# A change to a kernel

A Trainium2 kernel in raw Bass. Each change is traced through the code before it is run; then its result is given, and at the end why.

## The inputs

From the reference program:

~~~python
kernel_name = 'mk_flamingo_gated_d2_seqx_r2_d0c4ad'
~~~

The reference program's inputs, by name, type and shape:

~~~text
x: float32 [4, 1024, 1024]
ctx_2048: float32 [4, 1024, 1024]
g_xattn: float32 [2]
g_ffn: float32 [2]
L0_ffn_weight: float32 [1024, 1024]
L0_ffn_norm_weight: float32 [1024]
L1_ffn_router_w: float32 [1024, 8]
L1_ffn_Wa: float32 [8, 1024, 128]
L1_ffn_Wb: float32 [8, 128, 1024]
~~~

## The kernel

This version passes the check below. Parts that the changes do not touch are left out, as marked.

~~~python
from contextlib import ExitStack
import concourse.bass as bass
from concourse import mybir
P = 128
B, S, D = 4, 1024, 1024
TILES = B * S // P
PER_BATCH = S // P
KB = D // P
HALF = 512
E, RANK = 8, 128
HEAD_ROWS = 128
FP8_MAX, ACT_EPS, W_EPS = 448.0, 1e-4, 1e-6
LN_EPS, RMS_EPS = 1e-5, 1e-6
QP, SCALE_EPS = 127.0, 1e-5
NORM_EPS = 1e-12
AMP = 256.0
W_AMP = 2.0 ** 15
PROB_AMP = 1024.0
HID_SHRINK = 2.0 ** -12
ROUND_INT = 1.5 * 2.0 ** 23
ROUND_FP8 = 1.5 * 2.0 ** 20
# ... lines 22 to 28 stand in the diff
ACT = mybir.ActivationFunctionType
AX = mybir.AxisListType
# ... lines 31 to 42 stand in the diff
        self.sem, self.per = sem, per
    def at(self, tile, k=None, shift=0):
        return tile * self.per + (self.per * shift + (self.per if k is None else k))
# ... lines 46 to 51 stand in the diff
    def rows(t, tile):
        return t[ds(tile * P, P), :]
    with ExitStack() as stack:
        def sb(name, shape, dt=F32):
            return stack.enter_context(nc.sbuf_tensor(name, shape, dt))
        def signal(name, per=1):
            return Signal(stack.enter_context(nc.semaphore(name)), per)
        def signals(name, n, per=1):
            return [signal(f"{name}{i}", per) for i in range(n)]
        tern = sb("tern", [P, KB, D], F16)
        wa_hi, wa_lo = sb("wa_hi", [P, KB, D], F16), sb("wa_lo", [P, KB, D], F16)
        wb_hi, wb_lo = sb("wb_hi", [P, E, D], F16), sb("wb_lo", [P, E, D], F16)
        probs = sb("probs", [P, 2 * KB * D], F16)
        arena = [probs[:, 0:KB * D], probs[:, KB * D:]] + [sb(f"arena{i}", [P, KB * D], F16) for i in range(2, 4)]
        slot = [sb(f"slot{i}", [P, D]) for i in range(14)]
        gamma_b = sb("gamma_b", [P, D])
        rw_hl = sb("rw_hl", [P, KB, 2 * E], F16)
        gate_in, gate = sb("gate_in", [P, 4]), sb("gate", [P, 4])
        neg_half, neg_one = sb("neg_half", [P, TILES]), sb("neg_one", [P, 1])
        half_pow = sb("half_pow", [P, TILES])
        head_tab = sb("head_tab", [P, TILES, 3])
        row_tab = sb("row_tab", [P, TILES, 2])
        row_ab = sb("row_ab", [P, TILES])
# ... lines 75 to 78 left out
        def small(n=1):
            used[0] += n
            return tiny[:, used[0] - n:used[0]]
# ... lines 82 to 84 left out
        XP = [a2[:, i] for i in range(4)] + [a3[:, i] for i in range(3)]
        XS = a3[:, 3]
        XSTEP, CSTEP = XS.bitcast(BF16)[:, 0:D], slot[3][:].bitcast(BF16)[:, 0:D]
        XC = [slot[i] for i in range(3)]
        SQ, GSQ = slot[4], slot[10]
        XQ = lo_hi(slot[5])
# ... lines 91 to 110 stand in the diff
        cjunk = slot[13][:, HALF + 2 * BK:HALF + 3 * BK]
        cam = slot[13][:, HALF + 3 * BK:HALF + 3 * BK + 2 * PER_BATCH].rearrange("p (b i) -> p b i", b=2)
        diag = slot[13][:, D - 2 * P:D].bitcast(F16).rearrange("p (b n) -> p b n", b=2)
        cham, crh, cbm, crb = small(PER_BATCH), small(PER_BATCH), small(), small()
        cmx, cown, crec, crk = small(), small(), small(), small(2)
        cdq, ct2, cdh, cdl = small(), small(), small(), small()
        ecol = small(B)
        wst, wfin = small(3 * KB), small(4)
        wsum, wmax = small(), small()
# ... lines 120 to 126 stand in the diff
        Y = T3
        Q2, Q2T = lo_hi(slot[7])
        QHL = (lo_hi(slot[8]), lo_hi(slot[9]))
        K2, V2 = ([arena[2][:, (4 * i + 2 * par) * D:(4 * i + 2 * par + 2) * D] for par in range(2)] for i in range(2))
        P2, T42 = [slot[i][:].bitcast(F16) for i in (12, 13)], slot[10][:].bitcast(F16)
# ... lines 132 to 135 left out
        KHL, VHL = [halves(k) for k in K2], [halves(v) for v in V2]
# ... lines 137 to 155 left out
        g_turn, g_spread = accs[0:1, 0, 0:P], accs[:, 1, 0:1]
        def blocks(ap):
            return ap.rearrange("p (k n) -> p k n", k=ap.shape[1] // P)
        def spread(ap, n=P):
# ... lines 160 to 166 stand in the diff
        c_s = signal("c_s", 2)
        x_in, x_st, x_ra, x_rs, x_xc = (signals("x_in", 2, 16), signal("x_st", 3), signal("x_ra"), signal("x_rs"),
# ... lines 169 to 183 stand in the diff
                                           signal("l3_lo"))
        kx_in, k_hi, k_lo, k_turned = signal("kx_in", 16), signal("k_hi"), signal("k_lo"), signal("k_turned", 16)
        s_sc, s_mx, s_nb, s_exp, s_ri = (signal("s_sc", 8), signal("s_mx", 8), signal("s_nb", 8),
                                         signal("s_exp", 8), signal("s_ri", 16))
        s_ph, s_pl, s_pv, s_x3 = signal("s_ph", 8), signal("s_pl", 8), signal("s_pv", 2), signal("s_x3", 2)
# ... lines 189 to 197 left out
        def weight_tile(kind, r):
            if kind == 0:
                return w0[ds(r * P, P), :]
            if kind == 1:
# ... lines 202 to 227 stand in the diff
            sp.dma_start(rw_raw, router_w.rearrange("(k p) e -> p k e", p=P)).then_inc(rw_in.sem, 16)
            def load_x(n):
                after(sp, x_xc, n - 2)
                if n >= X_RING:
                    sp.wait_ge(x1_out.sem, x1_out.at(n - X_RING))
                    sp.wait_ge(e_sq.sem, e_sq.at(n - X_RING))
                sp.dma_start(XP[n % X_RING], rows(x_rows, n)).then_inc(x_in[n % 2].sem, 16)
# ... lines 235 to 250 stand in the diff
                after(sp, mm1, n - 2)
                for i in range(2):
                    sp.dma_start_transpose(blocks(XT[n % 2][i]), XHL[n % 2][i]).then_inc(x_turned[n % 2].sem, 16)
            def turn_w0(r):
                sp.wait_ge(w_tern.sem, w_tern.at(r))
                sp.dma_start_transpose(tern[:, :, r * P:(r + 1) * P], W0T).then_inc(w_turned.sem, 16)
# ... lines 257 to 279 stand in the diff
            sp.wait_ge(w_lo_set.sem, w_lo_set.at(KB - 1))
            sp.dma_start(KX[:], rows(c_rows, 0)).then_inc(kx_in.sem, 16)
            sp.wait_ge(go.sem, 1)
            def load_k(n):
                after(sp, k_lo, n - 1)
                sp.dma_start(KX[:], rows(c_rows, n)).then_inc(kx_in.sem, 16)
# ... lines 286 to 347 left out
            sp.wait_ge(o_out.sem, o_out.at(TILES - 1))
        @block.gpsimd
        def _(pool):
            pool.memset(ident, 0.0).then_inc(ids.sem, 1)
            pool.memset(neg_half[:], -0.5)
            pool.memset(ones, 1.0).then_inc(ids.sem, 1)
            for e in range(E):
# ... lines 355 to 381 stand in the diff
                if n >= 2:
                    pool.wait_ge(x_turned[n % 2].sem, x_turned[n % 2].at(n // 2 - 1))
                pool.tensor_tensor(blocks(XHL[n % 2][1]), blocks(XQ[n % 2]), spread(xdl[:, n % 4]), ALU.mult)\
                    .then_inc(x_lo.sem, 1)
            def x_round(n):
                pool.wait_ge(x_u.sem, x_u.at(n))
                after(pool, x_hi, n - 2)
                after(pool, x_lo, n - 2)
                pool.tensor_tensor(XQ[n % 2], XC[n % 3][:], XSTEP, ALU.subtract).then_inc(x_q.sem, 1)
            def c_round(m):
                if m >= PER_BATCH:
                    pool.wait_ge(c_s.sem, c_s.at(m))
                    pool.tensor_tensor(C[m % C_RING], C[m % C_RING], CSTEP, ALU.add).then_inc(c_u.sem, 1)
                pool.wait_ge(c_u.sem, c_u.at(m))
                after(pool, c_fill, m - 2)
                pool.tensor_tensor(CQ[m % 2], C[m % C_RING], CSTEP, ALU.subtract).then_inc(c_q.sem, 1)
            def c_tables(b):
                heads = slice(b * PER_BATCH, (b + 1) * PER_BATCH)
                pool.wait_ge(cf_d.sem, cf_d.at(b, 8))
                pool.tensor_scalar(head_tab[:, heads, 0], crh[:], AMP, 1.0, ALU.mult, ALU.mult).then_inc(cf_tab.sem, 1)
                pool.tensor_scalar(head_tab[:, heads, 1], cham[:], HEAD_ROWS ** -0.5 / (AMP * AMP), 1.0, ALU.mult,
# ... lines 403 to 410 stand in the diff
                pool.tensor_tensor(wab[:], wam[:, 0:1], wam[:, 1:2], ALU.mult).then_inc(wf_pool.sem, 1)
                pool.tensor_scalar(rcol[:], wam[:, 2:3], 1.0 / (AMP * AMP), 1.0, ALU.mult, ALU.mult).then_inc(wf_pool.sem, 1)
                pool.tensor_scalar(wgate[:], wsc[:], gate[:, 2:3], 1.0 / QP, ALU.mult, ALU.mult).then_inc(wf_pool.sem, 1)
# ... lines 414 to 442 stand in the diff
                pool.tensor_scalar(a[:], mv[:, 1:2], LN_EPS, 1.0 / (AMP * AMP), ALU.add, ALU.mult).then_inc(p.sem, 1)
                pool.wait_ge(p.sem, p.at(n, 1))
                pool.tensor_tensor(rs[:], a[:], neg_half[:, 0:1], ALU.pow).then_inc(p.sem, 1)
                pool.wait_ge(p.sem, p.at(n, 2))
                pool.tensor_scalar(nb[:], mv[:, 0:1], rs[:], -1.0, ALU.mult, ALU.mult).then_inc(p.sem, 1)
            def query_low(n):
                pool.wait_ge(l3_hi.sem, l3_hi.at(n))
                pool.tensor_tensor(QHL[n % 2][1], T3[:], QHL[n % 2][0], ALU.subtract).then_inc(l3_lo.sem, 1)
# ... lines 451 to 468 left out
            for n in range(-1, TILES + 1):
# ... lines 470 to 492 left out
                if prev:
                    hidden_low(n - 1, 1)
                if cur:
# ... lines 496 to 507 stand in the diff
                                       scale=factors[:, k:k + 1])
                a.then_inc(sig.sem, 1)
            def centre(n):
                i = n % 2
                act.wait_ge(x_in[i].sem, x_in[i].at(n // 2))
                act.wait_ge(x_st.sem, x_st.at(n))
                after(act, x_q, n - 3)
                act.activation(XC[n % 3][:], XP[n % X_RING], ACT.Identity, bias=xmv[:, i, 0:1], scale=-1.0)\
                   .then_inc(x_xc.sem, 1)
            def x_scale(n):
                act.wait_ge(x_k.sem, x_k.at(n))
# ... lines 519 to 525 stand in the diff
            def c_scale(m):
                b, i = divmod(m, PER_BATCH)
                if i == 0:
                    act.wait_ge(cf_k.sem, cf_k.at(b))
                act.activation(C[m % C_RING], C[m % C_RING], ACT.Identity, scale=crk[:, b % 2:b % 2 + 1])\
                   .then_inc(c_v.sem, 1)
            def c_evict(m):
# ... lines 533 to 536 left out
                for part, (grain, sig) in enumerate(((FILL_HI, c_hi), (FILL_LO, c_lo))):
                    act.activation(w_out[part][b % 2][:, :, :, i * CHUNK:(i + 1) * CHUNK], filled[:, part], ACT.Identity,
                                   scale=1.0 / grain).then_inc(sig.sem, 1)
            def x1_square(n):
                act.wait_ge(e_st.sem, e_st.at(n))
                after(act, e_max, n - 1)
# ... lines 543 to 571 stand in the diff
                act.activation(KHL[n % 2][0], KX[:], ACT.Identity, scale=head_tab[:, n, 0:1]).then_inc(k_hi.sem, 1)
            def exp(n, c):
                act.wait_ge(s_mx.sem, s_mx.at(n, c + 1))
                act.activation(nbias[c % 2][:], nmx[c % 2][:], ACT.Identity, scale=head_tab[:, n, 1:2]).then_inc(s_nb.sem, 1)
# ... lines 576 to 580 left out
                act.activation(PF[c % 2], sc[:, c % 2, :], ACT.Exp, bias=nbias[c % 2][:], scale=head_tab[:, n, 1:2],
                               accum_out=rsum[c % 2][:]).then_inc(s_exp.sem, 1)
# ... lines 583 to 611 left out
            for n in range(-1, TILES + 1):
# ... lines 613 to 648 left out
                if cur:
                    prob_high(n, 6)
                    exp(n, 7)
# ... lines 652 to 658 stand in the diff
                pe.transpose(c_spread, wide, ident).then_inc(cf_spread.sem, 1)
            def fill(m):
                b, i = divmod(m, PER_BATCH)
                pe.wait_ge(c_q.sem, c_q.at(m))
# ... lines 663 to 672 left out
            def product(j, ks):
                w = j // PER_BATCH % 2
                hi, lo = XT[j % 2]
                for k in ks:
                    cols = slice(k * P, (k + 1) * P)
# ... lines 678 to 684 left out
            for j in range(FIRST, TILES):
                if is_x(j):
                    if j % PER_BATCH == 0:
                        pe.wait_ge(c_lo.sem, c_lo.at(j + PER_BATCH - 1))
                    pe.wait_ge(x_turned[j % 2].sem, x_turned[j % 2].at(j // 2))
                    after(pe, e_x1, j - 2)
                    product(j, range(KB // 2))
                if j in TABLE_STEPS:
# ... lines 693 to 698 stand in the diff
                    pe.wait_ge(wf_dve.sem, 8)
                    pe.wait_ge(c_lo.sem, c_lo.at(TILES - 1))
                    pe.transpose(w_spread, wide[0:4, :], ident[0:4, 0:4]).then_inc(wf_pe.sem, 1)
                if is_x(j):
                    product(j, range(KB // 2, KB)).then_inc(mm1.sem, 1)
                if is_c(j + C_FILL):
                    if j + C_FILL == W_TURN_AFTER + 1:
                        pe.wait_ge(wf_dve.sem, 6)
# ... lines 707 to 712 left out
            def three_pass_half(a, h, l_hi, l_lo, r_hi, r_lo, ks=range(KB)):
                cols = slice(h * HALF, (h + 1) * HALF)
# ... lines 715 to 736 left out
            def values(n, h, ks):
# ... lines 738 to 746 left out
                for j in ks:
                    cols = slice(j * P, (j + 1) * P)
# ... lines 749 to 790 left out
            every, early, late = range(KB), range(KB // 2), range(KB // 2, KB)
# ... lines 792 to 826 left out
        def _(dve):
# ... lines 828 to 843 left out
            def x_round_start(n):
                after(dve, x_q, n - 1)
                round_step(XC[n % 3][:], XSTEP, x_v, x_s, n)
                round_add(XC[n % 3][:], XSTEP, x_s, x_u, n)
            def c_round_start(m):
                after(dve, c_q, m - 1)
                round_step(C[m % C_RING], CSTEP, c_v, c_s, m)
                if m < PER_BATCH:
                    round_add(C[m % C_RING], CSTEP, c_s, c_u, m)
# ... lines 853 to 880 stand in the diff
                i = b % 2
                dve.wait_ge(cf_spread.sem, cf_spread.at(b))
                after(dve, cf_tab, b - 1)
                dve.tensor_reduce(csafe.rearrange("p (n k) -> p n k", k=KB),
                                  c_spread.rearrange("p (n h k) -> p n k h", h=2, k=KB), AX.X, ALU.max).then_inc(cf_d.sem, 1)
# ... lines 886 to 916 left out
            def finish_x1(n):
# ... lines 918 to 921 left out
                dve.scalar_tensor_tensor(out=XP[n % X_RING], in0=sc[:, n % 2, :], scalar=ecol[:, b:b + 1], in1=XP[n % X_RING],
                                         op0=ALU.mult, op1=ALU.add, accum_out=esum[:, i:i + 1]).then_inc(e_x1.sem, 1)
                dve.wait_ge(e_x1.sem, e_x1.at(n))
                dve.tensor_scalar(row_tab[:, n, 0:1], esum[:, i:i + 1], -1.0 / D, None, ALU.mult).then_inc(e_st.sem, 1)
            def x1_max(n):
# ... lines 927 to 936 stand in the diff
                dve.tensor_reduce(wfin[:, 0:1], wst[:, 0:KB], AX.X, ALU.add).then_inc(wf_dve.sem, 1)
                dve.tensor_reduce(wfin[:, 1:2], wst[:, KB:2 * KB], AX.X, ALU.max).then_inc(wf_dve.sem, 1)
                dve.tensor_reduce(wfin[:, 2:3], wst[:, 2 * KB:3 * KB], AX.X, ALU.max).then_inc(wf_dve.sem, 1)
                dve.tensor_reduce(wfin[:, 3:4], rw_raw, AX.XY, ALU.max, apply_absolute_value=True)\
                   .then_inc(wf_dve.sem, 1)
            def weight_widest():
                dve.wait_ge(wf_pe.sem, 1)
                dve.tensor_reduce(wmax[0:4, :], w_turn, AX.X, ALU.max).then_inc(wf_dve.sem, 1)
                dve.tensor_reduce(wsum[0:1, :], accs[0:1, 2, 0:P], AX.X, ALU.add).then_inc(wf_dve.sem, 1)
# ... lines 946 to 949 left out
            def weight_factors():
                dve.wait_ge(wf_pe.sem, 2)
                dve.tensor_scalar(wsc[:], w_spread[:, 0:1], 1.0 / (D * D), SCALE_EPS, ALU.mult, ALU.max)
                dve.tensor_scalar(wam[:], w_spread[:, 1:4], TINY, None, ALU.max).then_inc(wf_dve.sem, 1)
                dve.wait_ge(wf_dve.sem, 9)
                dve.reciprocal(winv[:], wsc[:])
                dve.reciprocal(winvs[:], wam[:]).then_inc(wf_dve.sem, 1)
            def router_split():
                dve.wait_ge(wf_pool.sem, 5)
                dve.tensor_scalar(rw_hl[:, :, 0:E], rw_raw, wamp[:, 2:3], None, ALU.mult).then_inc(wf_dve.sem, 1)
                dve.wait_ge(wf_dve.sem, 11)
                dve.scalar_tensor_tensor(out=rw_hl[:, :, E:2 * E], in0=rw_raw, scalar=wamp[:, 2:3],
# ... lines 962 to 980 stand in the diff
            c_factors(0)
            for j in range(FIRST, LAST + 1):
# ... lines 983 to 997 stand in the diff
                if is_c(j + C_ROUND):
# ... lines 999 to 1012 stand in the diff
                if j == PREP:
                    router_split()
# ... lines 1015 to 1021 stand in the diff
            dve.tensor_reduce(gone[0:1, :], g_turn, AX.X, ALU.max).then_inc(g_dve.sem, 1)
            dve.wait_ge(g_dve.sem, 2)
            dve.tensor_scalar(wide[0:1, :], ones[0:1, :], gone[0:1, :], None, ALU.mult).then_inc(g_dve.sem, 1)
            dve.wait_ge(g_pe.sem, 2)
            dve.tensor_scalar(gsc[:], g_spread, SCALE_EPS, None, ALU.max).then_inc(g_dve.sem, 1)
            dve.wait_ge(g_dve.sem, 4)
            dve.reciprocal(ginv[:], gsc[:]).then_inc(g_dve.sem, 1)
            dve.wait_ge(g_dve.sem, 5)
# ... lines 1030 to 1056 left out
            def key_low(n):
                dve.wait_ge(k_hi.sem, k_hi.at(n))
                hi, lo = KHL[n % 2]
# ... lines 1060 to 1068 left out
            def finish_x3(n, h):
                cols = slice(h * HALF, (h + 1) * HALF)
# ... lines 1071 to 1108 left out
            def weigh_hidden(n, h):
                cols = slice(h * HALF, (h + 1) * HALF)
# ... lines 1111 to 1116 left out
            def finish_x4(n, h):
                cols = slice(h * HALF, (h + 1) * HALF)
# ... lines 1119 to 1195 left out
~~~

## The check

Each version is built for the chip and then run in the instruction-level simulator with its race detector on. The run must end, and the outputs must be finite and agree with the reference within bounds. A version can fail by a data race, a semaphore race, a deadlock, NaN or inf, wrong values, a read of memory that it has not written, or a refusal by the build. The simulator fills memory that was never written with NaN and refuses most reads of bytes that still belong to an earlier tile.

## Change 1, to the kernel above

~~~diff
--- before.py
+++ after.py
@@ -22,7 +22,7 @@
 FP8_MIN_NORMAL = 2.0 ** -6
 EXP_MASK = 0x7F80
 SPLIT7 = 2.0 ** 17 + 1.0
-TINY = 1e-30
+TINY = 1e-17
 F32, F16, BF16 = mybir.dt.float32, mybir.dt.float16, mybir.dt.bfloat16
 U32, U16 = mybir.dt.uint32, mybir.dt.uint16
 ALU = mybir.AluOpType
@@ -31,12 +31,16 @@
 ds = bass.ds
 FIRST, LAST = -11, TILES + 1
 C_SCALE, C_ROUND, C_FILL, C_EVICT, C_MAX = 11, 10, 9, 8, 19
-STAT, PREP = 9, 24
+PREP = 24
 X_RING, C_RING = 7, 11
 GROUPS, GROUP_ROWS, CHUNK = 16, 64, 8
 TABLE_STEPS = tuple(PER_BATCH * b - 11 for b in range(1, B))
 C_BEFORE_TURN = {b: PER_BATCH * b - 11 + C_EVICT if b else -1 for b in range(B)}
 W_TURN_AFTER = PREP - 3 + C_EVICT
+STAT_STEPS = 21
+C_GROUPS = ((0, 4), (4, 4), (8, 3))
+C_PAIRS = {11: 2, 12: 0, 13: 2, 14: 0}
+X_EARLY, NORM_COLS = 2, 4
 FILL_HI, FILL_LO = 2.0 ** 6, 2.0 ** 14
 class Signal:
     def __init__(self, sem, per):
@@ -46,6 +50,7 @@
 def flamingo_two_layers(nc, x, ctx_in, g_xattn, g_ffn, w0, gamma, router_w, wa, wb, out):
     x_rows = x.rearrange("b s d -> (b s) d")
     c_rows = ctx_in.rearrange("b s d -> (b s) d")
+    c_columns = ctx_in.rearrange("b (s r) (k q) -> b k s r q", s=GROUPS, k=KB)
     c_sets = ctx_in.rearrange("b (s r) (k q) -> b r s k q", s=GROUPS, k=KB)
     o_rows = out.rearrange("b s d -> (b s) d")
     x1_rows = nc.dram_tensor("x1_scratch", (B * S, D), F32, kind="Internal").ap()
@@ -91,20 +96,27 @@
         XHL = [lo_hi(slot[6]), lo_hi(slot[7])]
         XT = [lo_hi(slot[8]), lo_hi(slot[9])]
         WST = [slot[11], slot[12]]
-        W0, WA_RAW, WB_RAW = slot[11], slot[12], slot[3]
+        RAW = [slot[11][:], slot[12][:], slot[3][:]]
         ident = slot[13][:, 0:P]
         rw_raw = slot[13][:, P:P + KB * E].rearrange("p (k e) -> p k e", k=KB)
         ones = slot[13][:, 256:256 + P]
         wide = slot[13][:, 384:HALF]
         W0T = slot[13][:, HALF:D].bitcast(F16)
+        PREP_LATE = ((4, 25), (5, 26), (6, 27))
         rings = [quarters(t[:].rearrange("p e n -> p (e n)").bitcast(F32)) for t in (tern, wb_hi, wb_lo)]
         C = [ring[:, i] for ring in rings for i in range(4)][:C_RING]
         CQ = lo_hi(rings[2][:, 3])
+        RAW_EARLY = [rings[1][:, 2], rings[1][:, 3], rings[2][:, 2]]
+        RAW_LATE = [XP[slot_x] for slot_x, _ in PREP_LATE]
+        def raw(kind, r):
+            if r % 2 == 0:
+                return RAW[kind]
+            return (RAW_EARLY if r < KB // 2 else RAW_LATE)[kind]
         w_hi = [wa_hi[:], arena[0][:].rearrange("p (k n) -> p k n", k=KB)]
         w_lo = [wa_lo[:], arena[1][:].rearrange("p (k n) -> p k n", k=KB)]
         xst, xmv, xa_, xrstd = small(12), sb("xmv", [P, 2, 2]), small(), small(2)
         xam, xsafe, xrec, xk = small(KB), sb("xsafe", [P, 2, KB]), small(KB), sb("xk", [P, 2, KB])
-        xd, xt1, xt2 = small(KB), small(KB), small(KB)
+        xt2, eps8, top8x = small(KB), small(KB), small(KB)
         xdh, xdl = (slot[13][:, 192 + i * 32:224 + i * 32].rearrange("p (a k) -> p a k", a=4) for i in range(2))
         BK = PER_BATCH * KB
         own_block, csafe = slot[13][:, HALF:HALF + BK], slot[13][:, HALF + BK:HALF + 2 * BK]
@@ -120,7 +132,7 @@
         wsc, winv, wam, winvs, wamp, wab, ocol, rcol = (
             small(), small(), small(3), small(3), small(3), small(),
             small(), small())
-        ea, ec, ejunk, eab = (slot[6][:, i * TILES:(i + 1) * TILES] for i in range(4))
+        ea, ec, ejunk, eab = (small(TILES) for i in range(4))
         esum = small(2)
         gmax, gone, gsc, ginv, gq, wgate, c2col = (small() for i in range(7))
         X2, KX, T3, T4 = (slot[0], slot[1], slot[2]), slot[3], slot[5], slot[6]
@@ -160,7 +172,7 @@
             return ap.unsqueeze(2).to_broadcast([P, ap.shape[1], n])
         const_in, ids, gates, rw_in = signal("const_in", 16), signal("ids"), signal("gates"), signal("rw_in", 16)
         gsq, blocked = signal("gsq"), signal("blocked")
-        c_in = signals("c_in", C_RING, 16 * CHUNK)
+        c0_in, c_in = signals("c0_in", len(C_GROUPS), 16 * KB), signals("c_in", C_RING, 16 * CHUNK)
         ca_max, cf_wide, cf_spread = signal("ca_max"), signal("cf_wide", 2), signal("cf_spread")
         cf_d, cf_k, cf_diag, cf_tab = signal("cf_d", 12), signal("cf_k"), signal("cf_diag", 2), signal("cf_tab", 4)
         c_v, c_u, c_q, c_fill, c_hi, c_lo = (signal(f"c_{n}") for n in ("v", "u", "q", "fill", "hi", "lo"))
@@ -169,15 +181,16 @@
                                         signal("x_xc"))
         x_am, x_k, x_v, x_s, x_u, x_q = (signal("x_am", 3), signal("x_k"), signal("x_v"), signal("x_s", 2), signal("x_u"),
                                          signal("x_q"))
-        x_d, x_hi, x_lo, x_turned = signal("x_d", 5), signal("x_hi"), signal("x_lo"), signals("x_turned", 2, 32)
+        x_d, x_hi, x_lo, x_turned = signal("x_d", 3), signal("x_hi"), signal("x_lo"), signals("x_turned", 2, 32)
         mm1, e_x1, x1_out, e_st, e_sq, e_max = (signal("mm1"), signal("e_x1"), signal("x1_out", 16), signal("e_st"),
                                                 signal("e_sq"), signal("e_max"))
         st_in, st_red = signals("st_in", 2, 16), signal("st_red")
         wf_dve, wf_pe, wf_pool = signal("wf_dve"), signal("wf_pe"), signal("wf_pool")
-        wp_in, w_n, w_clip, w_tern, w_turned = (signal("wp_in", 48), signal("w_n"), signal("w_clip"), signal("w_tern"),
+        wf_root = signal("wf_root")
+        wp_in, w_n, w_clip, w_tern, w_turned = (signals("wp_in", 2, 48), signal("w_n"), signal("w_clip"), signal("w_tern"),
                                                 signal("w_turned", 16))
         w_hi_set, w_lo_set = signal("w_hi_set", 2), signal("w_lo_set", 2)
-        g_pool, g_dve, g_pe, go = signal("g_pool"), signal("g_dve"), signal("g_pe"), signal("go")
+        g_pool, g_dve, g_pe, go = signal("g_pool", 3), signal("g_dve"), signal("g_pe"), signal("go")
         xa_in, s2_y, s2_qt, s2_mm, s2_x2 = (signals("xa_in", 3, 16), signal("s2_y", 3), signal("s2_qt", 16),
                                             signal("s2_mm"), signal("s2_x2"))
         l3_st, l3_p, l3_t, l3_hi, l3_lo = (signal("l3_st", 3), signal("l3_p", 3), signal("l3_t"), signal("l3_hi"),
@@ -202,26 +215,57 @@
                 return wa[:, ds(r * P, P), :].rearrange("e k r -> k e r")
             return wb[ds(r, 1), :, :].rearrange("e r n -> (e r) n")
         def weight_slot(t, kind):
-            return t[:].rearrange("p (e r) -> p e r", e=E) if kind == 1 else t[:]
+            return t.rearrange("p (e r) -> p e r", e=E) if kind == 1 else t
         def after(eng, sig, tile, k=None):
             if tile >= 0:
                 eng.wait_ge(sig.sem, sig.at(tile, k))
         def is_x(n):
             return 0 <= n < TILES
+        def maxima_of(j):
+            return [m for m in range(PER_BATCH, TILES)
+                    if j == (min(m - C_MAX + 1, -4) if m < 2 * PER_BATCH else m - C_MAX)]
+        def stats_of(j):
+            return [t for t in range(3 * KB) if t * STAT_STEPS // (3 * KB) == j]
         def is_c(m, start=0):
             return start <= m < TILES
         def load_c_rows(eng, m, r):
             b, i = divmod(m, PER_BATCH)
             ring = c_in[m % C_RING]
             eng.dma_start(C[m % C_RING][:, r * P:(r + 1) * P], c_sets[b, i * CHUNK + r]).then_inc(ring.sem, 16)
+        def load_c_columns(eng, m, count, k, sig):
+            b, i = divmod(m, PER_BATCH)
+            at = m % C_RING
+            ring = (tern, wb_hi, wb_lo)[at // 4][:].rearrange("p e n -> p (e n)").bitcast(F32)
+            dst = ring[k::KB, (at % 4) * D:(at % 4 + count) * D].rearrange("p (r q) -> p r q", q=P)
+            src = c_columns[b, k][:, i * CHUNK:(i + count) * CHUNK]
+            eng.dma_start(dst, src).then_inc(sig.sem, 16)
+        def c_loaded(eng, m):
+            for g, (first, count) in enumerate(C_GROUPS):
+                if first <= m < first + count:
+                    eng.wait_ge(c0_in[g].sem, c0_in[g].at(0))
+                    return
+            if C_PAIRS.get(m, 1) == 0:
+                m -= 1
+            earlier = [k for k in range(C_RING, m) if k % C_RING == m % C_RING and C_PAIRS.get(k, 1)]
+            eng.wait_ge(c_in[m % C_RING].sem, c_in[m % C_RING].at(len(earlier)))
         @block.sync
         def _(sp):
             def load_c(m):
-                after(sp, c_q, m - C_RING)
-                for r in range(CHUNK):
-                    load_c_rows(sp, m, r)
-            for m in range(0, PER_BATCH, 2):
-                load_c(m)
+                count = C_PAIRS.get(m, 1)
+                if count == 0:
+                    return
+                after(sp, c_q, m + count - 1 - C_RING)
+                if count == 2:
+                    for k in range(KB):
+                        load_c_columns(sp, m, count, k, c_in[m % C_RING])
+                else:
+                    for r in range(CHUNK):
+                        load_c_rows(sp, m, r)
+            for n in range(X_EARLY):
+                sp.dma_start(XP[n], rows(x_rows, n)).then_inc(x_in[n].sem, 16)
+            for g, (first, count) in enumerate(C_GROUPS):
+                for k in range(KB // 2):
+                    load_c_columns(sp, first, count, k, c0_in[g])
             sp.dma_start(gate_in[:, 0:2], g_xattn.partition_broadcast(P)).then_inc(const_in.sem, 16)
             sp.dma_start(gate_in[:, 2:4], g_ffn.partition_broadcast(P)).then_inc(const_in.sem, 16)
             sp.dma_start(gamma_b[:], gamma.partition_broadcast(P)).then_inc(const_in.sem, 16)
@@ -235,16 +279,20 @@
             def load_stat(t):
                 kind, r = divmod(t, KB)
                 after(sp, st_red, t - 2)
-                sp.dma_start(weight_slot(WST[t % 2], kind), weight_tile(kind, r)).then_inc(st_in[t % 2].sem, 16)
+                sp.dma_start(weight_slot(WST[t % 2][:], kind), weight_tile(kind, r)).then_inc(st_in[t % 2].sem, 16)
             def load_prep(r):
-                if r == 0:
+                if r < 2:
                     sp.wait_ge(st_red.sem, st_red.at(3 * KB - 1))
                     sp.wait_ge(c_q.sem, c_q.at(TILES - 1))
                 else:
-                    sp.wait_ge(w_lo_set.sem, w_lo_set.at(r - 1))
-                    sp.wait_ge(w_tern.sem, w_tern.at(r - 1))
-                for kind, t in enumerate((W0, WA_RAW, WB_RAW)):
-                    sp.dma_start(weight_slot(t, kind), weight_tile(kind, r)).then_inc(wp_in.sem, 16)
+                    sp.wait_ge(w_lo_set.sem, w_lo_set.at(r - 2))
+                    sp.wait_ge(w_tern.sem, w_tern.at(r - 2))
+                for kind in range(3):
+                    if r % 2 and r > KB // 2:
+                        tile = PREP_LATE[kind][1]
+                        sp.wait_ge(x1_out.sem, x1_out.at(tile))
+                        sp.wait_ge(e_sq.sem, e_sq.at(tile))
+                    sp.dma_start(weight_slot(raw(kind, r), kind), weight_tile(kind, r)).then_inc(wp_in[r % 2].sem, 16)
             def turn_x(n):
                 sp.wait_ge(x_hi.sem, x_hi.at(n))
                 sp.wait_ge(x_lo.sem, x_lo.at(n))
@@ -257,23 +305,25 @@
             def store_x1(n):
                 sp.wait_ge(e_x1.sem, e_x1.at(n))
                 sp.dma_start(rows(x1_rows, n), XP[n % X_RING]).then_inc(x1_out.sem, 16)
-            load_c(PER_BATCH)
+            for n in range(X_EARLY):
+                turn_x(n)
+            load_x(2)
+            load_x(3)
             for j in range(FIRST, LAST + 1):
-                if is_x(j + 5):
+                if is_x(j + 5) and j + 5 > 3:
                     load_x(j + 5)
-                if is_c(j + C_MAX + 1, PER_BATCH + 1):
+                if is_c(j + C_MAX + 1, C_RING):
                     load_c(j + C_MAX + 1)
-                if STAT - 1 <= j < STAT + 11:
-                    load_stat(2 * (j - STAT + 1))
-                    load_stat(2 * (j - STAT + 1) + 1)
-                if PREP - 1 <= j < PREP - 1 + KB:
-                    load_prep(j - PREP + 1)
-                if is_x(j + 1):
+                for t in stats_of(j + 1):
+                    load_stat(t)
+                if is_x(j + 1) and j + 1 >= X_EARLY:
                     turn_x(j + 1)
                 if PREP <= j < PREP + KB:
                     turn_w0(j - PREP)
                 if is_x(j - 1):
                     store_x1(j - 1)
+                if PREP - 2 <= j < PREP - 2 + KB:
+                    load_prep(j - PREP + 2)
             sp.wait_ge(x1_out.sem, x1_out.at(TILES - 1))
             for n in range(3):
                 sp.dma_start(X2[n][:], rows(x1_rows, n)).then_inc(xa_in[n].sem, 16)
@@ -355,27 +405,18 @@
                 pool.memset(experts[:, e:e + 1], float(e))
             pool.memset(neg_one[:], -1.0)
             pool.memset(half_pow[:], 0.5)
-            pool.wait_ge(ids.sem, 2)
+            pool.memset(eps8, ACT_EPS)
+            pool.memset(top8x, FP8_MAX).then_inc(ids.sem, 1)
+            pool.wait_ge(ids.sem, 3)
             pool.affine_select(out=ident, in_=ident, compare_op=ALU.not_equal, fill=1.0, base=0,
                                pattern=[[-1, P]], channel_multiplier=1).then_inc(ids.sem, 1)
-            pool.wait_ge(gates.sem, 1)
             def x_rstd(n):
                 i = n % 2
                 pool.wait_ge(x_st.sem, x_st.at(n))
+                after(pool, x_rs, n - 1)
                 pool.tensor_scalar(xa_[:], xmv[:, i, 1:2], LN_EPS, 1.0, ALU.add, ALU.mult).then_inc(x_ra.sem, 1)
                 pool.wait_ge(x_ra.sem, x_ra.at(n))
                 pool.tensor_tensor(xrstd[:, i:i + 1], xa_[:], neg_half[:, 0:1], ALU.pow).then_inc(x_rs.sem, 1)
-            def x_factors(n):
-                pool.wait_ge(x_am.sem, x_am.at(n, 2))
-                pool.tensor_scalar(xd[:], xsafe[:, n % 2], -AMP / FP8_MAX, 1.0, ALU.mult, ALU.mult).then_inc(x_d.sem, 1)
-                pool.wait_ge(x_d.sem, x_d.at(n, 1))
-                pool.tensor_scalar(xt1[:], xd[:], SPLIT7, 1.0, ALU.mult, ALU.mult).then_inc(x_d.sem, 1)
-                pool.wait_ge(x_d.sem, x_d.at(n, 2))
-                pool.tensor_tensor(xt2[:], xt1[:], xd[:], ALU.subtract).then_inc(x_d.sem, 1)
-                pool.wait_ge(x_d.sem, x_d.at(n, 3))
-                pool.tensor_tensor(xdh[:, n % 4], xt1[:], xt2[:], ALU.subtract).then_inc(x_d.sem, 1)
-                pool.wait_ge(x_d.sem, x_d.at(n, 4))
-                pool.tensor_tensor(xdl[:, n % 4], xd[:], xdh[:, n % 4], ALU.subtract).then_inc(x_d.sem, 1)
             def x_low(n):
                 pool.wait_ge(x_q.sem, x_q.at(n))
                 pool.wait_ge(x_d.sem, x_d.at(n))
@@ -403,8 +444,20 @@
                                    ALU.mult).then_inc(cf_tab.sem, 1)
                 pool.tensor_scalar(head_tab[:, heads, 2], cham[:], gate[:, 1:2], 1.0 / (AMP * PROB_AMP), ALU.mult,
                                    ALU.mult).then_inc(cf_tab.sem, 1)
-                pool.tensor_scalar(ecol[:, b:b + 1], cbm[:], gate[:, 0:1], 1.0 / (AMP * W_AMP), ALU.mult,
+                pool.tensor_scalar(ecol[:, b:b + 1], cbm[:], gate[:, 0:1], -1.0 / (FP8_MAX * W_AMP), ALU.mult,
                                    ALU.mult).then_inc(cf_tab.sem, 1)
+            def weight_roots():
+                pool.wait_ge(wf_dve.sem, 4)
+                pool.tensor_tensor(wfin[:, 1:3], wfin[:, 1:3], half_pow[:, 0:2], ALU.pow).then_inc(wf_root.sem, 1)
+            def row_norms(first, count):
+                cols = slice(first, first + count)
+                pool.wait_ge(e_sq.sem, e_sq.at(first + count - 1))
+                pool.tensor_scalar(ea[:, cols], row_tab[:, cols, 1], (1.0 + RMS_EPS) / D, RMS_EPS * LN_EPS, ALU.mult,
+                                   ALU.add).then_inc(g_pool.sem, 1)
+                pool.wait_ge(g_pool.sem, g_pool.at(first // NORM_COLS, 1))
+                pool.tensor_tensor(ec[:, cols], ea[:, cols], neg_half[:, cols], ALU.pow).then_inc(g_pool.sem, 1)
+                pool.wait_ge(e_max.sem, e_max.at(first + count - 1))
+                pool.tensor_tensor(eab[:, cols], row_ab[:, cols], half_pow[:, cols], ALU.pow).then_inc(g_pool.sem, 1)
             def weight_factors():
                 pool.wait_ge(wf_dve.sem, 10)
                 pool.tensor_scalar(wamp[:], winvs[:], AMP, 1.0, ALU.mult, ALU.mult).then_inc(wf_pool.sem, 1)
@@ -414,29 +467,31 @@
                 pool.wait_ge(wf_pool.sem, 2)
                 pool.tensor_scalar(ocol[:], wab[:], gate[:, 3:4], 1.0 / (AMP ** 3 * HID_SHRINK), ALU.mult,
                                    ALU.mult).then_inc(wf_pool.sem, 1)
+            for n in range(X_EARLY):
+                x_rstd(n)
+            for n in range(X_EARLY):
+                x_round(n)
+                x_low(n)
+            pool.wait_ge(gates.sem, 1)
             c_tables(0)
             for j in range(FIRST, LAST + 1):
-                if is_x(j + 1):
+                if is_x(j + 1) and j + 1 >= X_EARLY:
                     x_low(j + 1)
-                if is_x(j + 4):
+                if is_x(j + 4) and j + 4 >= X_EARLY:
                     x_rstd(j + 4)
-                if is_x(j + 3):
-                    x_factors(j + 3)
                 if j in TABLE_STEPS:
                     c_tables((j + 11) // PER_BATCH)
                 if j == PREP - 1:
                     weight_factors()
-                if is_x(j + 2):
+                if j == PREP - 3:
+                    weight_roots()
+                if is_x(j + 2) and j + 2 >= X_EARLY:
                     x_round(j + 2)
                 if is_c(j + C_ROUND):
                     c_round(j + C_ROUND)
-            pool.wait_ge(e_sq.sem, e_sq.at(TILES - 1))
-            pool.tensor_scalar(ea[:], row_tab[:, :, 1], (1.0 + RMS_EPS) / D, RMS_EPS * LN_EPS, ALU.mult,
-                               ALU.add).then_inc(g_pool.sem, 1)
-            pool.wait_ge(g_pool.sem, 1)
-            pool.tensor_tensor(ec[:], ea[:], neg_half[:], ALU.pow).then_inc(g_pool.sem, 1)
-            pool.wait_ge(e_max.sem, e_max.at(TILES - 1))
-            pool.tensor_tensor(eab[:], row_ab[:], half_pow[:], ALU.pow).then_inc(g_pool.sem, 1)
+                if PREP <= j < PREP + TILES // NORM_COLS - 1:
+                    row_norms((j - PREP) * NORM_COLS, NORM_COLS)
+            row_norms(TILES - NORM_COLS, NORM_COLS)
             pool.wait_ge(go.sem, 1)
             def ln_factors(n, st, p, mv, a, rs, nb):
                 pool.wait_ge(st.sem, st.at(n))
@@ -496,12 +551,9 @@
                     row_factor(n, 7)
         @block.scalar
         def _(act):
-            for m in range(1, PER_BATCH, 2):
-                for r in range(CHUNK):
-                    load_c_rows(act, m, r)
-            act.wait_ge(const_in.sem, 48)
-            act.activation(gate[:], gate_in[:], ACT.Tanh).then_inc(gates.sem, 1)
-            act.activation(GSQ[:], gamma_b[:], ACT.Square).then_inc(gsq.sem, 1)
+            for g, (first, count) in enumerate(C_GROUPS):
+                for k in range(KB // 2, KB):
+                    load_c_columns(act, first, count, k, c0_in[g])
             def by_block(dst, src, factors, sig):
                 for k in range(KB):
                     a = act.activation(dst[:, k * P:(k + 1) * P], src[:, k * P:(k + 1) * P], ACT.Identity,
@@ -519,7 +571,7 @@
                 by_block(XC[n % 3], XC[n % 3], xk[:, n % 2], x_v)
             def x_high(n):
                 act.wait_ge(x_q.sem, x_q.at(n))
-                act.wait_ge(x_d.sem, x_d.at(n, 4))
+                act.wait_ge(x_d.sem, x_d.at(n, 2))
                 if n >= 2:
                     act.wait_ge(x_turned[n % 2].sem, x_turned[n % 2].at(n // 2 - 1))
                 by_block(XHL[n % 2][0], XQ[n % 2], xdh[:, n % 4], x_hi)
@@ -543,29 +595,46 @@
                 act.activation(SQ[:], XP[n % X_RING], ACT.Square, bias=row_tab[:, n, 0:1],
                                accum_out=row_tab[:, n, 1:2]).then_inc(e_sq.sem, 1)
             def weight_high(r):
-                act.wait_ge(wp_in.sem, wp_in.at(r))
-                act.activation(W0[:], W0[:], ACT.Identity, scale=winv[:]).then_inc(w_n.sem, 1)
-                act.activation(wa_hi[:, r, :], WA_RAW[:], ACT.Identity, scale=wamp[:, 0:1]).then_inc(w_hi_set.sem, 1)
-                act.activation(wb_hi[:, r, :], WB_RAW[:], ACT.Identity, scale=wamp[:, 1:2]).then_inc(w_hi_set.sem, 1)
+                act.wait_ge(wp_in[r % 2].sem, wp_in[r % 2].at(r // 2))
+                if r >= KB // 2:
+                    act.wait_ge(w_lo_set.sem, w_lo_set.at(KB // 2 - 1))
+                act.activation(raw(0, r), raw(0, r), ACT.Identity, scale=winv[:]).then_inc(w_n.sem, 1)
+                act.activation(wa_hi[:, r, :], raw(1, r), ACT.Identity, scale=wamp[:, 0:1]).then_inc(w_hi_set.sem, 1)
+                act.activation(wb_hi[:, r, :], raw(2, r), ACT.Identity, scale=wamp[:, 1:2]).then_inc(w_hi_set.sem, 1)
+            def weight_stat(t):
+                act.wait_ge(st_in[t % 2].sem, st_in[t % 2].at(t // 2))
+                act.activation(WST[t % 2][:], WST[t % 2][:], ACT.Abs if t < KB else ACT.Square,
+                               accum_out=wst[:, t:t + 1]).then_inc(st_red.sem, 1)
+            for n in range(X_EARLY):
+                centre(n)
+            for n in range(X_EARLY):
+                x_scale(n)
+            for n in range(X_EARLY):
+                x_high(n)
+            act.wait_ge(const_in.sem, 48)
+            act.activation(gate[:], gate_in[:], ACT.Tanh).then_inc(gates.sem, 1)
+            act.activation(GSQ[:], gamma_b[:], ACT.Square).then_inc(gsq.sem, 1)
             for j in range(FIRST, LAST + 1):
                 if j == PREP:
                     act.wait_ge(wf_pool.sem, 5)
                     act.wait_ge(mm1.sem, mm1.at(PREP - 1))
                     act.wait_ge(c_q.sem, c_q.at(TILES - 1))
-                if is_x(j + 1):
+                if is_x(j + 1) and j + 1 >= X_EARLY:
                     x_high(j + 1)
                 if is_c(j + C_EVICT):
                     c_evict(j + C_EVICT)
-                if is_x(j + 3):
+                if is_x(j + 3) and j + 3 >= X_EARLY:
                     x_scale(j + 3)
-                if is_x(j + 4):
+                if is_x(j + 4) and j + 4 >= X_EARLY:
                     centre(j + 4)
                 if is_c(j + C_SCALE):
                     c_scale(j + C_SCALE)
+                if is_x(j - 1):
+                    x1_square(j - 1)
+                for t in stats_of(j):
+                    weight_stat(t)
                 if PREP <= j < PREP + KB:
                     weight_high(j - PREP)
-                if is_x(j - 1):
-                    x1_square(j - 1)
             act.wait_ge(go.sem, 1)
             def key_high(n):
                 act.wait_ge(kx_in.sem, kx_in.at(n))
@@ -652,7 +721,7 @@
                     prob_high(n, 7)
         @block.tensor
         def _(pe):
-            pe.wait_ge(ids.sem, 3)
+            pe.wait_ge(ids.sem, 4)
             def c_spread_max(b):
                 pe.wait_ge(cf_wide.sem, cf_wide.at(b))
                 after(pe, c_lo, C_BEFORE_TURN[b])
@@ -693,6 +762,7 @@
                     c_spread_max((j + 11) // PER_BATCH)
                 if j == PREP - 3:
                     pe.wait_ge(wf_dve.sem, 4)
+                    pe.wait_ge(wf_root.sem, 1)
                     pe.wait_ge(c_lo.sem, c_lo.at(W_TURN_AFTER))
                     pe.transpose(w_turn, wfin[:], ident).then_inc(wf_pe.sem, 1)
                 if j == PREP - 1:
@@ -853,28 +923,43 @@
             def x_stats(n):
                 i = n % 2
                 dve.wait_ge(x_in[i].sem, x_in[i].at(n // 2))
+                after(dve, x_st, n - 1)
                 row_stats(XP[n % X_RING], xst, xmv[:, i], x_st, n)
             def x_max(n):
                 i = n % 2
                 dve.wait_ge(x_xc.sem, x_xc.at(n))
+                after(dve, x_k, n - 1)
+                after(dve, x_d, n - 1)
                 dve.tensor_reduce(xam[:], blocks(XC[n % 3][:]), AX.X, ALU.max, apply_absolute_value=True)\
                    .then_inc(x_am.sem, 1)
                 dve.wait_ge(x_am.sem, x_am.at(n, 1))
                 dve.wait_ge(x_rs.sem, x_rs.at(n))
-                dve.tensor_scalar(xsafe[:, i], xam[:], xrstd[:, i:i + 1], ACT_EPS, ALU.mult, ALU.max).then_inc(x_am.sem, 1)
+                dve.scalar_tensor_tensor(out=xsafe[:, i], in0=xam[:], scalar=xrstd[:, i:i + 1], in1=eps8, op0=ALU.mult,
+                                         op1=ALU.max).then_inc(x_am.sem, 1)
                 dve.wait_ge(x_am.sem, x_am.at(n, 2))
                 dve.reciprocal(xrec[:], xsafe[:, i]).then_inc(x_am.sem, 1)
                 dve.wait_ge(x_am.sem, x_am.at(n, 3))
-                dve.tensor_scalar(xk[:, i], xrec[:], xrstd[:, i:i + 1], FP8_MAX, ALU.mult, ALU.mult).then_inc(x_k.sem, 1)
+                dve.scalar_tensor_tensor(out=xk[:, i], in0=xrec[:], scalar=xrstd[:, i:i + 1], in1=top8x, op0=ALU.mult,
+                                         op1=ALU.mult).then_inc(x_k.sem, 1)
+                x_factors(n)
+            def x_factors(n):
+                d, hi, lo = xsafe[:, n % 2], xdh[:, n % 4], xdl[:, n % 4]
+                dve.scalar_tensor_tensor(out=xt2[:], in0=d, scalar=SPLIT7, in1=d, op0=ALU.mult,
+                                         op1=ALU.subtract).then_inc(x_d.sem, 1)
+                dve.wait_ge(x_d.sem, x_d.at(n, 1))
+                dve.scalar_tensor_tensor(out=hi, in0=d, scalar=SPLIT7, in1=xt2[:], op0=ALU.mult,
+                                         op1=ALU.subtract).then_inc(x_d.sem, 1)
+                dve.wait_ge(x_d.sem, x_d.at(n, 2))
+                dve.tensor_tensor(lo, d, hi, ALU.subtract).then_inc(x_d.sem, 1)
             def c_max(m):
                 b, i = divmod(m, PER_BATCH)
-                dve.wait_ge(c_in[m % C_RING].sem, c_in[m % C_RING].at(m // C_RING))
+                c_loaded(dve, m)
                 dve.tensor_reduce(cam[:, b % 2, i:i + 1], C[m % C_RING], AX.X, ALU.max, apply_absolute_value=True)\
                    .then_inc(ca_max.sem, 1)
             def c_widest(b):
                 dve.wait_ge(ca_max.sem, ca_max.at(PER_BATCH * (b + 1) - 1))
                 dve.tensor_reduce(cmx[:], cam[:, b % 2, :], AX.X, ALU.max).then_inc(cf_wide.sem, 1)
-                dve.wait_ge(ids.sem, 3)
+                dve.wait_ge(ids.sem, 4)
                 dve.wait_ge(cf_wide.sem, cf_wide.at(b, 1))
                 dve.tensor_scalar(wide, ones, cmx[:], None, ALU.mult).then_inc(cf_wide.sem, 1)
             def c_factors(b):
@@ -927,10 +1012,6 @@
                 dve.wait_ge(e_sq.sem, e_sq.at(n))
                 dve.tensor_tensor_reduce(out=SQ[:], in0=SQ[:], in1=GSQ[:], scale=1.0, scalar=0.0, op0=ALU.mult,
                                          op1=ALU.max, accum_out=row_ab[:, n:n + 1]).then_inc(e_max.sem, 1)
-            def weight_stat(t):
-                dve.wait_ge(st_in[t % 2].sem, st_in[t % 2].at(t // 2))
-                dve.tensor_reduce(wst[:, t:t + 1], WST[t % 2][:], AX.X, ALU.add if t < KB else ALU.max,
-                                  apply_absolute_value=True).then_inc(st_red.sem, 1)
             def weight_sums():
                 dve.wait_ge(st_red.sem, st_red.at(3 * KB - 1))
                 dve.wait_ge(rw_in.sem, 16)
@@ -962,19 +1043,28 @@
                                          in1=rw_hl[:, :, 0:E], op0=ALU.mult, op1=ALU.subtract).then_inc(wf_dve.sem, 1)
             def ternary_round(r):
                 dve.wait_ge(w_n.sem, w_n.at(r))
-                dve.tensor_scalar(W0[:], W0[:], 1.0, -1.0, ALU.min, ALU.max).then_inc(w_clip.sem, 1)
+                w = raw(0, r)
+                dve.tensor_scalar(w, w, 1.0, -1.0, ALU.min, ALU.max).then_inc(w_clip.sem, 1)
                 dve.wait_ge(w_clip.sem, w_clip.at(r))
                 after(dve, w_turned, r - 1)
-                dve.tensor_scalar(W0T, W0[:], ROUND_INT, ROUND_INT, ALU.add, ALU.subtract).then_inc(w_tern.sem, 1)
+                dve.tensor_scalar(W0T, w, ROUND_INT, ROUND_INT, ALU.add, ALU.subtract).then_inc(w_tern.sem, 1)
             def weight_low(r):
                 dve.wait_ge(w_hi_set.sem, w_hi_set.at(r))
-                for t, raw, hi, col in ((wa_lo, WA_RAW, wa_hi, 0), (wb_lo, WB_RAW, wb_hi, 1)):
-                    dve.scalar_tensor_tensor(out=t[:, r, :], in0=raw[:], scalar=wamp[:, col:col + 1], in1=hi[:, r, :],
+                for kind, t, hi, col in ((1, wa_lo, wa_hi, 0), (2, wb_lo, wb_hi, 1)):
+                    dve.scalar_tensor_tensor(out=t[:, r, :], in0=raw(kind, r), scalar=wamp[:, col:col + 1], in1=hi[:, r, :],
                                              op0=ALU.mult, op1=ALU.subtract).then_inc(w_lo_set.sem, 1)
-            dve.wait_ge(ids.sem, 3)
+            dve.wait_ge(ids.sem, 4)
             dve.tensor_reduce(own_block.rearrange("p (n k) -> p n k", k=KB),
                               ident.rearrange("p (n h k) -> p n k h", h=2, k=KB), AX.X, ALU.max).then_inc(blocked.sem, 1)
-            for m in range(PER_BATCH):
+            for n in range(X_EARLY):
+                x_stats(n)
+            for n in range(X_EARLY):
+                x_max(n)
+            for m in range(PER_BATCH // 2):
+                c_max(m)
+            for n in range(X_EARLY):
+                x_round_start(n)
+            for m in range(PER_BATCH // 2, PER_BATCH):
                 c_max(m)
             dve.wait_ge(blocked.sem, 1)
             c_widest(0)
@@ -983,15 +1073,15 @@
                 if j == 1:
                     dve.wait_ge(const_in.sem, 48)
                     dve.wait_ge(gsq.sem, 1)
-                if is_x(j + 3):
+                if is_x(j + 3) and j + 3 >= X_EARLY:
                     x_max(j + 3)
-                if is_x(j + 4):
+                if is_x(j + 4) and j + 4 >= X_EARLY:
                     x_stats(j + 4)
                 if is_x(j - 2):
                     x1_max(j - 2)
                 if j == PREP - 1:
                     weight_factors()
-                if is_x(j + 2):
+                if is_x(j + 2) and j + 2 >= X_EARLY:
                     x_round_start(j + 2)
                 if j in TABLE_STEPS:
                     c_factors((j + 11) // PER_BATCH)
@@ -999,14 +1089,11 @@
                     c_round_start(j + C_ROUND)
                 if is_x(j - 1):
                     finish_x1(j - 1)
-                if is_c(j + C_MAX, PER_BATCH):
-                    c_max(j + C_MAX)
+                for m in maxima_of(j):
+                    c_max(m)
                 if j + 1 in TABLE_STEPS:
                     c_widest((j + 12) // PER_BATCH)
-                if STAT <= j < STAT + 12:
-                    weight_stat(2 * (j - STAT))
-                    weight_stat(2 * (j - STAT) + 1)
-                if j == STAT + 11:
+                if j == STAT_STEPS - 1:
                     weight_sums()
                 if j == PREP - 3:
                     weight_widest()
@@ -1015,7 +1102,7 @@
                 if PREP <= j < PREP + KB:
                     ternary_round(j - PREP)
                     weight_low(j - PREP)
-            dve.wait_ge(g_pool.sem, 3)
+            dve.wait_ge(g_pool.sem, g_pool.at(TILES // NORM_COLS - 1))
             dve.tensor_tensor_reduce(out=ejunk[:], in0=eab[:], in1=ec[:], scale=1.0, scalar=0.0, op0=ALU.mult,
                                      op1=ALU.max, accum_out=gmax[:]).then_inc(g_dve.sem, 1)
             dve.wait_ge(g_pe.sem, 1)
~~~

### Trace

1. The hunks, in order.
- `TINY` goes from 1e-30 to 1e-17.
- `STAT` goes; `STAT_STEPS`, `C_GROUPS`, `C_PAIRS`, `X_EARLY`, `NORM_COLS` arrive; `PREP` stays 24.
- `c_columns` is a new view of the context.
- `RAW`, `RAW_EARLY`, `RAW_LATE`, `raw()` give two sets of raw weight buffers. `eps8` and `top8x` replace `xd` and `xt1`. `ea..eab` move from `slot[6]` to `small(TILES)`.
- Signals: `c0_in`, `wf_root`, `x_d` per 3, `wp_in` as two signals, `g_pool` per 3.
- SP: column loads of context, two early x tiles, pairs, spread statistics, `load_prep` one step earlier and last in the step.
- Pool: `x_factors` leaves; `weight_roots` and `row_norms` arrive; `ids` reaches 4.
- ACT: early x tiles, `weight_stat`. PE: waits for `ids` 4 and `wf_root`. DVE: `x_factors`, `maxima_of`, `c_loaded`, `raw` in the preparation.

2. Column loads. `ring[k::KB, ...]` picks partitions k, k+8, ..., which is 16 of them; the source `c_columns[b, k][:, i*CHUNK:(i+count)*CHUNK]` is [16, 8*count, 128]. The old path puts (s k) on partition 8s+k, and so does the new one. `c0_in` per is 16*8 = 128, with four DMAs from SP and four from ACT. The groups cover m = 0..10, and slot 11 is `CQ`, untouched. Shapes and counts agree.

3. Can `c_loaded` wait for the wrong count? m=12 becomes 11: `c_in[0]`, no earlier, 128. m=22: slot 0, earlier [11], 256. m=23: slot 1, and k=12 has count 0 so it is skipped, 128, the first load on `c_in[1]`. m=25: slot 3, 14 skipped, 128. Each matches the loads issued. `load_c(11)` waits `c_q` of tile 1, so both slots of the pair are free.

4. `maxima_of`: m=8 at j=-10, m=14 and m=15 at -4, m=16 at -3, m=31 at 12. `c_widest(1)` runs at j=-4 after the maxima of that step, `c_widest(2)` at 4 after m=23. Nothing is skipped.

5. Early x tiles: is there a cycle? SP issues XP[0], XP[1] and its context loads before `turn_x(0)`. DVE runs `x_stats`, `x_max`, `c_max` 0..3, `x_round_start(0)`. ACT runs `centre`, `x_scale`, `x_high`; Pool runs `x_rstd`, `x_round`, `x_low`. `x_max(0)` needs `x_xc(0)` and `x_rs(0)`, both issued without need of later work; `x_round(0)` needs `x_u(0)`. `turn_x(0)` then gets `x_hi` and `x_lo`. The chain advances, and the later loop guards `>= X_EARLY` avoid repeats.

6. `x_factors` on DVE. `x_d` gets 3 increments; ACT waits `x_d.at(n, 2)`, after `hi`. `x_low` waits for all 3. Reuse of `xdh[:, n % 4]`: `x_max(n)` waits `x_xc(n)`, and `centre(n)` at ACT j=n-4 follows `x_high(n-3)`; `x_rs(n)` follows `x_low(n-3)` on Pool. `eps8` and `top8x` are written by Pool before the fourth `ids` increment, which DVE waits for with `dve.wait_ge(ids.sem, 4)`.

7. Statistics. `t*21//24`: t=0,1 at j=0, t=8,9 at 7, t=23 at 20. SP loads one step ahead, waiting `st_red(t-2)`; at SP j=6 `load_stat(9)` waits for t=7, done at ACT j=6, which needs SP work only through j=5. The sums of squares, rooted by `weight_roots` after `wf_dve` 4 and before `w_turn` through `wf_root`, bound the largest element, so they still serve as scales. The size of `tiny` is in lines left out; the 128 added columns cannot be checked.

8. Raw buffers at r=0..4. `load_prep(r)` runs at SP j = 22+r. r=0 and 1 wait for `st_red(23)` and `c_q(31)`. r=1 and 3 use quarters 2 and 3 of `wb_hi` and quarter 2 of `wb_lo`. `wb_hi[:, 4]` overlays quarter 2, and `weight_high(4)` waits `w_lo_set.at(KB // 2 - 1)` = 8, after the last reads of the r=3 raw tiles. `load_prep(2)` at j=24 waits `w_lo_set(0)` and `w_tern(0)` from DVE j=24; that needs ACT j=24 with tiles already turned. It advances.

9. Raw buffers at r=5. `if r % 2 and r > KB // 2` is true for 5. The slots are XP[4], XP[5], XP[6] with tiles 25, 26, 27, which agree with 25%7, 26%7, 27%7. Which stores has SP issued by then? The call is `load_prep(j - PREP + 2)`, so r=5 is at j=27. In that step `store_x1(j - 1)` runs first and stores tile 26.
- kind 0 waits `x1_out.at(25)` = 416: stored at j=26.
- kind 1 waits `x1_out.at(26)` = 432: stored just before at j=27.
- kind 2 waits `x1_out.at(27)` = 27*16+16 = 448.
Stores issued so far are tiles 0..26, 27*16 = 432.

10. Can anything else bring `x1_out` to 448? The store of tile 27 is `store_x1(27)`, issued by the same SP stream at j=28, after the wait. The printed increment of `x1_out` sits only in `store_x1`. SP executes its own stream in order, so it blocks on a store it has yet to issue. This does not depend on timing: the count tops out at 432.

11. Consequences. `turn_x(29)` at SP j=28 never comes, so PE waits at `x_turned` for tile 29; ACT stops in `weight_high(5)` on the missing kind 2 load of r=5, and DVE stops behind ACT at `w_n`. r=7 would be at j=29, after `store_x1(28)`, and would be satisfied; only r=5 is short, by one tile.

12. `row_norms`: first call at j=24 on columns 0..3, seven calls in the loop and one after it, eight in all; DVE waits `g_pool.at(7)` = 24 = 8*3. `e_max` of tile 3 is long done. Consistent.

13. Weighing. Steps 2 to 8 and 12 show ordered accesses. Step 9 is certain on every schedule: SP waits at j=27 for 448 while only 432 can arrive. The unseen size of `tiny` is the one earlier doubt. The forecast is a hang.

Verdict before the run: it deadlocks (chance of passing: 4 in 100).

### Result

The version failed with a semaphore race.

~~~text
SemaphoreRace: SP (I-630) waits for semaphore $153 x1_out >= 416, which can be met by SP (I-612) (incremented it to 416) and also by SP (I-626) (incremented it to 432): on hardware the wait may pass after either.
~~~

## Trying a fix

SP's wait I-630 for `x1_out` >= 416 is `x1_out.at(25)` = 25*16+16, kind 0 of `load_prep(5)` at j=27. I-612 is the store of tile 25 (j=26, to 416); I-626 is the store of tile 26 (to 432), issued just before the wait in j=27. Nothing orders 432 behind 416, so increments of both DMAs can make up the count. Kind 1's wait for 432 would be sound, but kind 2's 448 needs tile 27, stored only at j=28: the deadlock of step 9. The change's per-kind waits and its call step are at fault. A repair needs one wait, for every store issued, after tile 27's store. So r=5 moves to j=28, the other loads stay, and the wait is made once; r=7 follows it on SP.

~~~diff
--- before.py
+++ after.py
@@ -288,9 +288,9 @@
                     sp.wait_ge(w_lo_set.sem, w_lo_set.at(r - 2))
                     sp.wait_ge(w_tern.sem, w_tern.at(r - 2))
+                if r == KB // 2 + 1:
+                    tile = PREP_LATE[-1][1]
+                    sp.wait_ge(x1_out.sem, x1_out.at(tile))
+                    sp.wait_ge(e_sq.sem, e_sq.at(tile))
                 for kind in range(3):
-                    if r % 2 and r > KB // 2:
-                        tile = PREP_LATE[kind][1]
-                        sp.wait_ge(x1_out.sem, x1_out.at(tile))
-                        sp.wait_ge(e_sq.sem, e_sq.at(tile))
                     sp.dma_start(weight_slot(raw(kind, r), kind), weight_tile(kind, r)).then_inc(wp_in[r % 2].sem, 16)
             def turn_x(n):
@@ -323,6 +323,7 @@
                 if is_x(j - 1):
                     store_x1(j - 1)
-                if PREP - 2 <= j < PREP - 2 + KB:
-                    load_prep(j - PREP + 2)
+                for r in range(KB):
+                    if j == PREP - 2 + r + (r == KB // 2 + 1):
+                        load_prep(r)
             sp.wait_ge(x1_out.sem, x1_out.at(TILES - 1))
             for n in range(3):
~~~

At j=28 exactly tiles 0..27 are stored, 28*16 = 448, so the wait counts every issued increment and covers XP[4], XP[5] and XP[6]. `e_sq(27)` comes from ACT j=28, ahead of `weight_high(5)` at j=29, so no cycle appears. `load_prep(6)` follows in the same step and r=7 stays at j=29. The remaining risk is a fault the race hid: left-out lines, the size of `tiny`, or the accuracy of the new scales. Chance of passing: 82 in 100.

The patched version passed the check.

The run confirms that one wait for 448 at j=28, after the store of tile 27, clears both the race and the hang behind it; it was not run on a chip. The patch cures the fault. One wait is not the only repair, as the try has it: a semaphore for each store in flight would let each load wait for its own tile, with the wait for tile 27 still after that store. The patch gives up the two-step lead of r=5 alone, and the load into XP[4] now waits for tiles 26 and 27 as well. No other printed wait on `x1_out` needs mending. The unseen size of `tiny` and the new scales stood in the patched version, but no run tested those hunks alone.

## Why change 1 failed

The deciding rule is on the DMA page of the Trainium skill: with two DMAs in flight on one semaphore, a wait for the earlier one's count can pass before that one has landed.

Before the change `load_prep` had no wait on `x1_out`. `load_x` was safe, and still is, because at step j it awaits the store of tile j-2, the last one issued.

On a chip the kind 0 load into XP[4] could overwrite tile 25 while its store still reads it, if the load's write and the store's read of the same bytes go through different DMA engines; within one ring the later write comes after the earlier read. This was not run.

The trace in hindsight. Step 9 went wrong: "kind 0 waits `x1_out.at(25)` = 416: stored at j=26". It asked only whether the count could be reached, not which stores could supply it. The next line of the same step, tile 26 "stored just before at j=27", already put a second store in flight on that semaphore. Comparing the awaited value with the total issued would have shown the race.

Steps 9 and 10 are right that kind 2 asks for more than the stores issued can give; that hang follows from the code but was not reported by the run. The kind 0 wait comes earlier in SP's stream, so step 13 forecast a hang where the race was reported first.

To carry over. When a wait on a semaphore shared by successive DMAs is added or moved, compare the awaited value with the total of all DMAs issued by then: below the total, a later DMA may fill the count unless it was ordered after the awaited ones; above it, a stream that must itself issue the missing DMA hangs.
